# A change to a kernel

A Trainium2 kernel in raw Bass. Each change is traced through the code before it is run; then its result is given, and at the end why.

## The inputs

The reference program's inputs, by name, type and shape:

~~~text
x: float32 [8, 112, 256]
ctx_1024: float32 [8, 375, 256]
mask_BxS2_ik0: int32 [8, 375]
mask_BxS2_bk0: bool [8, 375]
mask_SxS2_bk1: bool [112, 375]
g_xattn: float32 [2]
g_ffn: float32 [2]
L0_xattn_w_q: float32 [256, 256]
L0_xattn_w_kv: float32 [256, 512]
L0_xattn_w_proj: float32 [256, 256]
L0_xattn_b_proj: float32 [256]
L0_xattn_g_x: float32 [256]
L0_xattn_b_x: float32 [256]
L0_xattn_g_kv: float32 [256]
L0_xattn_b_kv: float32 [256]
L0_ffn_clip_x: float32 [1]
L0_ffn_clip_down: float32 [1]
L0_ffn_w_gate: float32 [704, 256]
L0_ffn_w_up: float32 [704, 256]
L0_ffn_w_down: float32 [256, 704]
L1_xattn_Wq: float32 [256, 256]
L1_xattn_Wk: float32 [256, 256]
L1_xattn_Wv: float32 [256, 256]
L1_xattn_Wo: float32 [256, 256]
L1_xattn_bo: float32 [256]
L1_ffn_w_gate: float32 [704, 256]
L1_ffn_w_up: float32 [704, 256]
L1_ffn_w_down: float32 [256, 704]
~~~

## The kernel

This version passes the check below. Parts that the changes do not touch are left out, as marked.

~~~python
from contextlib import ExitStack
import concourse.bass as bass
from concourse import mybir
F32 = mybir.dt.float32
BF16 = mybir.dt.bfloat16
I32 = mybir.dt.int32
U32 = mybir.dt.uint32
U8 = mybir.dt.uint8
ALU = mybir.AluOpType
ACT = mybir.ActivationFunctionType
AX = mybir.AxisListType
NB, SQ, D = 8, 112, 256
SK, KC, KP = 375, 3, 125
H, HD = 16, 16
NF, FP, FC = 704, 768, 6
HALF = D // 128
GROUP = 4
NS = 3
STEPS = KC * (H // GROUP)
BLK = 16
WCOLS = FC * D
NBUF = 3
MW = -(-SK // 4)
EPS = 1e-5
QMAX = 127.0
SPLIT_TERMS = [(0, 0), (1, 0), (2, 0), (0, 1), (1, 1), (0, 2)]
ROWS_QK = HD * len(SPLIT_TERMS)
ROWS_S = ROWS_QK + 3
ROWS_T = ROWS_S + 3
# ... lines 30 to 32 left out
ROUND_INT = 1.5 * 2.0 ** 23
ROUND_FP4 = 2.0 ** 22
WHALF = FC * D // 2
# ... lines 36 to 38 left out
STAGE = {"T": "behind", "PV": "behind", "OUT": "behind", "S": "here", "A": "here", "K1": "ahead", "kh": "ahead",
# ... lines 40 to 42 left out
class Batch:
    def __init__(self, i, c):
        self.i, self.c = i, c
        self.n = i * NBUF + c
        self.buf = c % NBUF
        self.turn = i + c // NBUF
        self.reused = not isinstance(i, int) or c >= NBUF
    def shift(self, k):
        return Batch(self.i, self.c + k)
class Fp4Tiles:
    def __init__(self, step, steps, take, parts, n):
        self.step, self.steps, self.n = step, steps, n
        self.src, self.norm, self.const, self.grid = (take(parts, [n]) for _ in range(4))
# ... lines 56 to 59 left out
def steps(behind, here, ahead, far):
    exists = {"behind": behind, "here": here, "ahead": ahead, "far": far, "side": behind and far}
    for name in ORDER:
        kind = name.rstrip("0123456789")
        stage = STAGE.get(name, STAGE.get(kind, "side"))
        if exists[stage]:
            yield kind, int(name[len(kind):] or 0), stage
# ... lines 67 to 79 left out
def build_program(nc, a, out):
    ctx = ExitStack()
    with ctx:
        def sb(name, shape, dt=F32):
            return ctx.enter_context(nc.sbuf_tensor(name, shape, dt))
        def sem(name):
            return ctx.enter_context(nc.semaphore(name))
        psum = ctx.enter_context(nc.psum_tensor("psum", [128, 8, 512], F32))
        banks = [psum[:, i, :] for i in range(8)]
        s_bank, t_bank, pv_bank, prep = banks[0:3], banks[3:5], banks[5], banks[6:8]
        k_scr = nc.dram_tensor("k_scr", [NBUF, 3, D, SK], BF16).ap()
        q_scr = nc.dram_tensor("q_scr", [NBUF, 3, D, SQ], BF16).ap()
        keep_scr = nc.dram_tensor("keep_scr", [2, NB + 2, SK], BF16).ap()
        one_scr = nc.dram_tensor("one_scr", [2, H, SK], BF16).ap()
        fill_scr = nc.dram_tensor("fill_scr", [NB + 2, 3, SK], BF16).ap()
        x = sb("x", [SQ, NB + 1, D])
        ident = sb("ident", [128, 128])
        identb = sb("identb", [128, GROUP, 128], BF16)
# ... lines 98 to 102 left out
        x_stat = sb("x_stat", [SQ, NB, 6])
# ... lines 104 to 107 left out
        w_k = [sb(f"w_k{l}", [128, HALF, D]) for l in range(2)]
        w_v = [sb(f"w_v{l}", [128, HALF, D]) for l in range(2)]
# ... lines 110 to 112 left out
        w8 = [sb(f"w8_{n}", [128, WCOLS], BF16) for n in range(3)]
        wT1 = [sb(f"wT1_{n}", [128, WCOLS]) for n in range(3)]
        w8_max = sb("w8_max", [128, FC])
        w8_inv = sb("w8_inv", [128, FC])
# ... lines 117 to 123 stand in the diff
        w4_inv = sb("w4_inv", [128, WHALF // BLK])
        w4_tiny = sb("w4_tiny", [1, 2])
        ARENA = 27400
        arena = sb("arena", [128, ARENA])
        at = [0]
        def take(parts, dims, dt=F32):
            n = 1
            for d in dims:
                n *= d
            size = {F32: 1, I32: 1, U32: 1, BF16: 2, U8: 4}[dt]
            words = -(-n // size)
            words += words % 2
            v = arena[0:parts, at[0]:at[0] + words]
            at[0] += words
            assert at[0] <= ARENA, at[0]
            v = (v if dt == F32 else v.bitcast(dt))[:, 0:n]
            if len(dims) > 1:
                names = "abcd"[:len(dims)]
                v = v.rearrange(f"p ({' '.join(names)}) -> p {' '.join(names)}",
                                **{k: d for k, d in zip(names[1:], dims[1:])})
            return v
        craw = [take(128, [KC * D]) for _ in range(NBUF)]
        keepb = [take(128, [SK], BF16) for _ in range(NBUF)]
        xn = take(SQ, [D])
        ctxT0 = take(128, [HALF, SK])
        xT = take(128, [HALF, SQ])
        k32 = take(128, [HALF, SK])
        kr = take(128, [HALF, SK])
        kparts = take(128, [3, HALF, SK], BF16)
        q32 = take(128, [HALF, SQ])
# ... lines 154 to 162 stand in the diff
        oT = take(128, [GROUP, SQ])
        nmax = take(SQ, [H])
# ... lines 165 to 168 left out
        at[0] = PROLOGUE
# ... lines 170 to 176 left out
        m_int = take(NB + 2, [SK], I32)
        m_bytes = take(NB + 2, [MW], I32)
# ... lines 179 to 197 stand in the diff
        f_zq = take(SQ, [D])
        f_zT = take(128, [HALF, SQ])
# ... lines 200 to 203 left out
        x_loaded, ctx_loaded, small_loaded = sem("x_loaded"), [sem(f"ctx_loaded{i}") for i in range(2)], sem("small_loaded")
        w_o0_loaded = sem("w_o0_loaded")
        masks_loaded, w1_loaded = sem("masks_loaded"), sem("w1_loaded")
        ffn_w_loaded = [sem(f"ffn_w_loaded{l}") for l in range(2)]
        ident_ready, mask_rows_ready, mask_rows_stored = sem("ident_ready"), sem("mask_rows_ready"), sem("mask_rows_stored")
# ... lines 209 to 215 stand in the diff
        prologue_done, const_rows = sem("prologue_done"), [sem(f"const_rows{l}") for l in range(2)]
        const_step = sem("const_step")
        attn = []
        for l in range(2):
# ... lines 220 to 225 left out
                if l == 0 or n not in ("ctx_normed", "cT_mm", "cT0_ready", "cT1_ready")})
            for n in ("ctx_loaded", "rows_loaded"):
# ... lines 228 to 234 stand in the diff
        block = ctx.enter_context(nc.Block())
        @block.sync
        def _(sp):
# ... lines 238 to 248 left out
            sp.dma_start(one_scr[0], m_one).then_inc(one_stored, 16)
            sp.dma_start(one_scr[1], m_zero).then_inc(one_stored, 16)
            sp.wait_ge(mask_rows_ready, 1)
# ... lines 252 to 257 stand in the diff
                    if b.reused and l == 0:
# ... lines 259 to 278 stand in the diff
                                     q_scr[b.buf, part].rearrange("(h d) n -> d h n", d=HD)
                                     ).then_inc(s["rows_loaded"][b.buf], 16)
# ... lines 281 to 326 stand in the diff
            sp.wait_ge(y_stored, 16 * NB)
        @block.gpsimd
        def _(pool):
# ... lines 330 to 339 left out
            for l in range(2):
                s = attn[l]
                if l == 0:
                    pool.memset(w4_tiny[:, :], 0.0).then_inc(w4_ready, 1)
                    pool.wait_ge(prologue_done, 1)
                    pool.wait_ge(mask_rows_stored, 32)
# ... lines 346 to 355 stand in the diff
                    pool.wait_ge(s[resid], b.n + 1)
                    if b.reused or b.c:
                        pool.wait_ge(s[stored], b.n * 48)
                    pool.tensor_tensor(parts[:, 2], rest, parts[:, 1], ALU.subtract).then_inc(s[low], 1)
                def prepare(b):
                    split(b, q32, qparts, qr, "qh_ready", "qr_ready", "qm_ready", "ql_ready", "q_stored")
                    split(b, k32, kparts, kr, "kh_ready", "kr_ready", "km_ready", "kl_ready", "k_stored")
                def iteration(b, behind, here, ahead, far):
# ... lines 364 to 368 left out
                    if quantise_weights:
                        w = w4[b.c - 1][:, bass.ds(b.i * WHALF, WHALF)]
                        blocks, wide = w.rearrange("p (r n) -> p r n", n=BLK), [128, WHALF // BLK, BLK]
# ... lines 372 to 381 left out
                        pool.tensor_tensor(w, w4_const[:, :], w, ALU.subtract).then_inc(w4_pool, 1)
                        pool.wait_ge(w4_pool, b.n * 3)
# ... lines 384 to 391 stand in the diff
                    pool.wait_ge(g1["zT_mm"], m)
                pool.tensor_tensor(f_z.blocks(f_zq), f_z.blocks(f_z.grid), f_z.scale.unsqueeze(2).to_broadcast(f_z.wide), ALU.mult
# ... lines 394 to 410 left out
        def _(act):
# ... lines 412 to 418 left out
            for n, (dst, src) in enumerate(((lt[3][0:SQ, 0:NB], lt[2][0:SQ, 0:NB]), (lt[3][0:SQ, 0:NB], lt[2][0:SQ, 0:NB]),
                                            (lt[3][0:KP, :], lt[2][0:KP, :]))):
# ... lines 421 to 429 stand in the diff
                        act.activation(xT, bank[:, 0:HALF * SQ].rearrange("p (f n) -> p f n", f=HALF), ACT.Copy
                                       ).then_inc(s["xT_ready"], 1)
                    elif kind == "X" and l == 0:
                        act.wait_ge(s["cT_mm"], m.n * 2 + k + 1)
                        act.activation(ctxT0[:, k, :], bank[:, 0:SK], ACT.Copy).then_inc(s[f"cT{k}_ready"], 1)
                    elif kind == "Q":
                        act.wait_ge(s["q_mm"], m.n + 1)
                        if m.reused or m.c:
                            act.wait_ge(s["ql_ready"], m.n)
                        for f in range(HALF):
# ... lines 440 to 446 stand in the diff
                                       bank[0:KP, 0:D].rearrange("p (h d) -> p h d", h=H), ACT.Copy).then_inc(s["v_ready"], 1)
                    elif kind in ("kh", "qh"):
                        src, parts, name, halves = (k32, kparts, "k", HALF) if kind == "kh" else (q32, qparts, "q", HALF)
                        act.wait_ge(s[name + "32_ready"], (m.n + 1) * halves)
                        if m.reused or m.c:
                            act.wait_ge(s[name + "_stored"], m.n * 48)
                        act.activation(parts[:, 0], src, ACT.Copy).then_inc(s[name + "h_ready"], 1)
                    elif kind in ("km", "qm"):
                        src, parts, name = (kr, kparts, "k") if kind == "km" else (qr, qparts, "q")
                        act.wait_ge(s[name + "r_ready"], m.n + 1)
                        act.activation(parts[:, 1], src, ACT.Copy).then_inc(s[name + "m_ready"], 1)
# ... lines 458 to 464 stand in the diff
                            act.activation(nmT, s_bank[A_BANK][0:3 * H, :].bitcast(BF16)[:, 0:SQ], ACT.Copy).then_inc(s["nmT_ready"], 1)
                        elif kind == "T":
                            act.wait_ge(s["t_mm"], t.n * STEPS + k + 1)
                            act.activation(pr[k % 3], t_bank[k % 2][0:KP, 0:GROUP * SQ], ACT.Exp).then_inc(s["p_ready"], 1)
                        elif kind == "W" and k == 1 and l == 0:
                            act.wait_ge(w4_pool, b.n * 3 - 2)
                            act.wait_ge(ffn_w_loaded[1], 48)
# ... lines 472 to 490 stand in the diff
            act.activation(zT[:, 0, :], banks[0].bitcast(BF16)[:, 0:NB * SQ], ACT.Copy).then_inc(g0["zT0_ready"], 1)
            for n in range(2 * FC):
                act.wait_ge(g0["gate_mm"], n + 1)
                if n >= 2:
# ... lines 495 to 500 stand in the diff
            act.wait_ge(var_ready, 6)
# ... lines 502 to 526 left out
        def _(dve):
            count = [0]
            def chain(instruction):
                instruction.then_inc(step, 1)
                count[0] += 1
                dve.wait_ge(step, count[0])
# ... lines 533 to 595 left out
            def quantise_int8(n):
# ... lines 597 to 607 left out
                chain(last)
                chain(dve.tensor_scalar(w, w, -QMAX - 1.0, ROUND_INT, ALU.max, ALU.add))
# ... lines 610 to 616 stand in the diff
                            dve.wait_ge(s["kl_ready"], m.n)
                        dve.wait_ge(s["ctx_loaded"][m.buf], (m.turn + 1) * 32)
                        dve.scalar_tensor_tensor(k32[:, k, :], prep[BANK_OF[kind][k]][:, 0:SK], b_k[l][:, k:k + 1], keepb[m.buf],
                                                 ALU.add, ALU.mult).then_inc(s["k32_ready"], 1)
# ... lines 621 to 634 left out
                def iteration(b, behind, here, ahead, far):
                    t, m = b.shift(-1), b.shift(1)
                    for kind, k, stage in steps(behind, here, ahead, far):
# ... lines 638 to 696 left out
                        elif kind == "OUT":
                            dve.wait_ge(s["out_mm"], t.n + 1)
# ... lines 699 to 704 stand in the diff
                dve.memset(gm[0:1, 14:15], 0.0).then_inc(s["x_done"], 1)
# ... lines 706 to 726 stand in the diff
            def global_max(n, parts, scale_of, scale, inverse):
                dve.wait_ge(g0["colT_mm"], n + 1)
                dve.tensor_reduce(gm[0:1, 1:2], prep[1][0:1, 0:parts], AX.X, ALU.max).then_inc(g0["max_ready"], 1)
                dve.wait_ge(g0["bc_mm"], n + 1)
# ... lines 731 to 737 stand in the diff
            dve.tensor_reduce(gm[0:SQ, 0:1], z, AX.XY, ALU.max, apply_absolute_value=True).then_inc(g0["col_ready"], 1)
            global_max(0, SQ, gates[:, 4:5], gm[:, 2:3], gm[:, 3:4])
# ... lines 740 to 747 left out
            dve.tensor_copy(gm[0:1, 13:14], gm[0:1, 2:3]).then_inc(g0["diag_ready"], 1)
# ... lines 749 to 751 left out
            for n in range(2 * FC):
                f, hf = divmod(n, 2)
# ... lines 754 to 761 left out
            dve.tensor_reduce(gm[:, 0:1], gm[:, 4:4 + FC], AX.X, ALU.max).then_inc(g0["col_ready"], 1)
            global_max(1, 128, gates[:, 5:6], gm[:, 10:11], gm[:, 11:12])
            chain(dve.tensor_scalar(gm[:, 12:13], gm[:, 10:11], gates[:, 2:3], None, ALU.mult))
            dve.wait_ge(g0["sd_mm"], 1)
# ... lines 766 to 781 stand in the diff
                return x[:, bass.ds(b, 1), :].rearrange("p a n -> p (a n)")
            def quantise(chains, b, behind):
                done = {q.step: 0 for q, _ in chains}
# ... lines 785 to 848 left out
        def _(pe):
# ... lines 850 to 858 left out
            for kk in range(HALF):
# ... lines 860 to 875 stand in the diff
                    elif kind == "X" and l == 0:
                        if k == 0:
                            pe.wait_ge(s["ctx_normed"], m.n * KC + KC)
                            if m.reused or m.c:
                                pe.wait_ge(s["v_ready"], m.n * KC - 1)
                        else:
                            pe.wait_ge(s["cT0_ready"], m.n + 1)
                        for c in range(KC):
                            last = pe.transpose(bank[:, c * KP:(c + 1) * KP], craw[m.buf][0:KP, c * D + k * 128:c * D + k * 128 + 128], ident[0:KP, 0:KP])
                        last.then_inc(s["cT_mm"], 1)
                    elif kind == "Q":
                        pe.wait_ge(s["xT_ready"], m.n + 1)
                        for f in range(HALF):
                            for kk in range(HALF):
                                last = pe.matmul(bank[:, f * SQ:(f + 1) * SQ], w_q[l][:, kk, f * 128:f * 128 + 128], xT[:, kk, :],
# ... lines 891 to 904 stand in the diff
                        if k == 0:
                            pe.wait_ge(s["k32_ready"], (m.n + 1) * HALF)
# ... lines 907 to 913 stand in the diff
                    t, m = b.shift(-1), b.shift(1)
                    for kind, k, stage in steps(behind, here, ahead, far):
# ... lines 916 to 919 left out
                        elif kind == "S":
# ... lines 921 to 931 left out
                            dst = s_bank[k % NS][0:SQ, 0:SK]
# ... lines 933 to 948 left out
                        elif kind == "PV":
                            c, g = divmod(k, H // GROUP)
                            pe.wait_ge(s["p_ready"], t.n * STEPS + k + 1)
                            if k == 0:
                                pe.wait_ge(s["o_ready"], t.n + 1)
                                pe.wait_ge(s["v_ready"], (t.n + 1) * KC)
                            for j in range(GROUP):
                                last = pe.matmul(pv_bank[32 * j:32 * j + 32, g * SQ:(g + 1) * SQ], vx[t.buf][:, c, GROUP * g + j, :],
                                                 pr[k % 3][:, j * SQ:(j + 1) * SQ], start=c == 0 and g == 0, stop=c == KC - 1,
# ... lines 958 to 963 stand in the diff
                            for g in range(GROUP):
                                last = pe.matmul(s_bank[OUT_BANK][0:SQ, 0:D], oT[:, g, :], w_o[l][:, g, :], start=g == 0, stop=g == GROUP - 1)
                            last.then_inc(s["out_mm"], 1)
                        elif stage in ("ahead", "far"):
                            prep_step(kind, k, m if stage == "ahead" else b.shift(2))
                if l:
# ... lines 970 to 980 stand in the diff
                pe.transpose(prep[1][0:1, 0:parts], gm[0:parts, 0:1], ident[0:parts, 0:parts]).then_inc(g0["colT_mm"], 1)
                pe.wait_ge(g0["max_ready"], n + 1)
# ... lines 983 to 1001 stand in the diff
                    last = pe.transpose(banks[kk].bitcast(BF16)[:, b * SQ:(b + 1) * SQ], zq[:, b, kk * 128:kk * 128 + 128],
                                        identb[0:SQ, 0, 0:SQ])
                last.then_inc(g0["zT_mm"], 1)
            pe.wait_ge(g0["diag_ready"], 1)
# ... lines 1006 to 1011 left out
            for n in range(2 * FC):
                f, hf = divmod(n, 2)
                if n >= 3:
                    pe.wait_ge(g0["h_ready"], n - 2)
                for w, name, off in ((0, "gate_mm", 0), (1, "up_mm", 1)):
                    for kk in range(HALF):
# ... lines 1018 to 1026 stand in the diff
                    last = pe.matmul(banks[b % 4][0:SQ, 0:D], hq[:, f, b * SQ:(b + 1) * SQ], wT0[2][:, f * D:(f + 1) * D],
                                     start=f == 0, stop=f == FC - 1)
                last.then_inc(g0["down_mm"], 1)
# ... lines 1030 to 1036 left out
            def ffn_iteration(b, behind, here, ahead, far):
# ... lines 1038 to 1058 left out
                if behind:
                    pe.wait_ge(g1["hT_ready"], 2 * b)
                    for f in range(FC):
                        last = pe.matmul(banks[7][0:SQ, 0:D], f_hT[:, f, :], wT1[2][:, f * D:(f + 1) * D], start=f == 0, stop=f == FC - 1)
# ... lines 1063 to 1081 stand in the diff
    from concourse.bass_utils import run_bass_kernel_spmd
    v = {k: np.asarray(t) for k, t in inputs.items()}
# ... lines 1084 to 1124 left out
~~~

## The check

Each version is built for the chip and then run in the instruction-level simulator with its race detector on. The run must end, and the outputs must be finite and agree with the reference within bounds. A version can fail by a data race, a semaphore race, a deadlock, NaN or inf, wrong values, a read of memory that it has not written, or a refusal by the build. The simulator fills memory that was never written with NaN and refuses most reads of bytes that still belong to an earlier tile. The race detector takes semaphore waits and drains, with what follows from them, as order. Queue order serves between TensorE's matmuls and transposes, except in the row-tile case below; on another engine it does not order a compute instruction's write after an earlier compute instruction's read, whatever the distance. It also counts as data races, when nothing orders them, two engines on one PSUM bank and 32-partition quadrant, reads included; two matmuls from different row tiles of one tiling mode into one bank and quadrant; and two Pool instructions in which different Q7 cores both read or both write the same 16 partitions, the cores being counted from each operand's start partition. A wait on an engine's compute instruction covers its earlier compute instructions. Most reads of SBUF or PSUM bytes last written under another tensor's name are refused, padding included.

## Change 1, to the kernel above

~~~diff
--- before.py
+++ after.py
@@ -117,7 +117,7 @@
         s_w0 = [sb(f"s_w0_{n}", [128, FC]) for n in range(3)]
         maskqk = sb("maskqk", [SQ, SK], BF16)
         carrier = sb("carrier", [1, NS])
-        gm = sb("gm", [128, 16])
+        gm = sb("gm", [128, 20])
         w4 = [sb(f"w4_{n}", [128, WCOLS]) for n in range(3)]
         w4_const = sb("w4_const", [128, WHALF])
         w4_scale = sb("w4_scale", [128, WHALF // BLK])
@@ -154,9 +154,13 @@
         qr = take(128, [HALF, SQ])
         qparts = take(128, [3, HALF, SQ], BF16)
         PROLOGUE = at[0]
-        kx = [take(128, [H, SK], BF16) for _ in range(NBUF)]
-        qx = [take(128, [H, SQ], BF16) for _ in range(NBUF)]
-        vx = [take(KP, [KC, H, 2 * HD]) for _ in range(NBUF)]
+        kx, qx, vx = [None] * NBUF, [None] * NBUF, [None] * NBUF
+        for i in (0, 2, 1):
+            kx[i] = take(128, [H, SK], BF16)
+            qx[i] = take(128, [H, SQ], BF16)
+            vx[i] = take(KP, [KC, H, 2 * HD])
+            if i == 0:
+                FFN = at[0]
         pr = [take(KP, [GROUP * SQ]) for _ in range(3)]
         rden = take(128, [GROUP * SQ])
         rdup = take(128, [GROUP * SQ])
@@ -179,19 +183,23 @@
         m_keep = take(NB + 2, [SK])
         m_rows = take(NB + 2, [5, SK], BF16)
         mqk_bytes = take(SQ, [MW], I32)
-        at[0] = 0
+        at[0] = FFN
+        wT0 = [take(128, [WCOLS], BF16) for n in range(3)]
+        assert at[0] <= FFN + H * SK // 2
+        at_z = at[0]
         z = take(SQ, [NB, D])
         zr = take(SQ, [NB, D])
+        at[0] = at_z
+        hT = take(128, [FC, NB * SQ])
+        at_z = at[0]
         zq = take(SQ, [NB, D], BF16)
+        at[0] = at_z
+        hq = take(128, [FC, NB * SQ], BF16)
         zT = take(128, [HALF, NB * SQ], BF16)
-        hT = take(128, [FC, NB * SQ])
-        hr = take(128, [FC, NB * SQ])
-        hq = take(128, [FC, NB * SQ], BF16)
         sil = [take(128, [NB * SQ // 2]) for _ in range(2)]
         yt = [take(SQ, [D]) for _ in range(2)]
         sd_bc = take(SQ, [D])
         diag = take(128, [HALF, 128])
-        wT0 = [take(128, [WCOLS], BF16) for n in range(3)]
         at[0] = 0
         f_z = Fp4Tiles("zstep", Z_STEPS, take, SQ, D)
         f_h = Fp4Tiles("hstep", H_STEPS, take, SQ, NF)
@@ -209,7 +217,8 @@
         step = sem("vector_step")
         gexp_ready, var_ready, std_ready = sem("gexp_ready"), sem("var_ready"), sem("std_ready")
         w0_scaled, bias_mm, bias_ready = sem("w0_scaled"), sem("bias_mm"), sem("bias_ready")
-        wq_ready, wT_mm, wT_ready = sem("wq_ready"), sem("wT_mm"), sem("wT_ready")
+        wq_ready = sem("wq_ready")
+        wT_mm, wT_ready = [sem(f"wT_mm{l}") for l in range(2)], [sem(f"wT_ready{l}") for l in range(2)]
         one_row, one_stored, ones_beside_v = sem("one_row"), sem("one_stored"), [sem(f"ones_beside_v{l}") for l in range(2)]
         w4_step, w4_scaled, w4_abs, w4_const_ready = sem("w4_step"), sem("w4_scaled"), sem("w4_abs"), sem("w4_const_ready")
         w4_pool, w4_ready = sem("w4_pool"), sem("w4_ready")
@@ -228,7 +237,7 @@
                 attn[l][n] = [sem(f"{n}{i}_{l}") for i in range(NBUF)]
         g0 = {n: sem(f"ffn0_{n}") for n in ("col_ready", "colT_mm", "max_ready", "bc_mm", "zq_ready", "zT_mm",
                                             "zT0_ready", "zT1_ready", "gate_mm", "up_mm", "sil_ready", "h_ready", "hq_ready",
-                                            "down_mm", "y_done", "diag_ready", "sd_mm")}
+                                            "down_mm", "y_done", "diag_ready", "sd_mm", "hclip_ready", "hq_rest_ready")}
         g1 = {n: sem(f"ffn1_{n}") for n in ("pad_ready", "zstep", "zq_ready", "zT_mm", "zT_ready", "gate_mm", "up_mm", "sil_ready",
                                             "hstep", "habs_ready", "hqa_ready", "hqb_ready", "hT_mm", "hT_ready", "down_mm", "y_ready")}
         y_stored = sem("y_stored")
@@ -252,6 +261,29 @@
             sp.dma_start(keep_scr.rearrange("l b n -> b l n"), m_rows[:, 0:2, :]).then_inc(mask_rows_stored, 16)
             sp.dma_start(fill_scr, m_rows[:, 2:5, :]).then_inc(mask_rows_stored, 16)
             sp.wait_ge(mask_rows_stored, 32)
+            def load_context(l, b):
+                s = attn[l]
+                src = a["ctx_T" if l else "ctx_n"][bass.ds(b.n, 1)].rearrange("a p n -> p (a n)")
+                dst = craw[b.buf][:, 0:HALF * SK] if l else craw[b.buf][0:KP, :]
+                sp.dma_start(dst, src).then_inc(s["ctx_loaded"][b.buf], 16)
+                sp.dma_start(keepb[b.buf], keep_scr[l, bass.ds(b.n, 1), :].to_broadcast([128, SK])
+                             ).then_inc(s["ctx_loaded"][b.buf], 16)
+            def store_keys(s, b):
+                for part, split in enumerate(("kh_ready", "km_ready", "kl_ready")):
+                    sp.wait_ge(s[split], b.n + 1)
+                    sp.dma_start(k_scr[b.buf, part].rearrange("(f p) n -> p f n", f=HALF),
+                                 kparts[:, part]).then_inc(s["k_stored"], 16)
+            def place_keys(s, b):
+                sp.wait_ge(s["k_stored"], (b.n + 1) * 48)
+                for g, (_, part) in enumerate(SPLIT_TERMS):
+                    sp.dma_start(kx[b.buf][HD * g:HD * g + HD],
+                                 k_scr[b.buf, part].rearrange("(h d) n -> d h n", d=HD)
+                                 ).then_inc(s["rows_loaded"][b.buf], 16)
+            def constant_rows(l, i):
+                sp.dma_start(kx[i][ROWS_QK:ROWS_T], one_scr[0:1].to_broadcast(
+                    [ROWS_T - ROWS_QK, H, SK])).then_inc(const_rows[l], 16)
+                sp.dma_start(qx[i][ROWS_QK:ROWS_T], one_scr[l:l + 1, :, 0:SQ].to_broadcast(
+                    [ROWS_T - ROWS_QK, H, SQ])).then_inc(const_rows[l], 16)
             for l in range(2):
                 s = attn[l]
                 def load(b):
@@ -259,20 +291,13 @@
                         sp.wait_ge(s["k32_ready"], (b.n - 2) * HALF)
                     elif b.reused:
                         sp.wait_ge(s["v_mm"], (b.n - 2) * KC)
-                    src = a["ctx_T" if l else "ctx_n"][bass.ds(b.n, 1)].rearrange("a p n -> p (a n)")
-                    dst = craw[b.buf][:, 0:HALF * SK] if l else craw[b.buf][0:KP, :]
-                    sp.dma_start(dst, src).then_inc(s["ctx_loaded"][b.buf], 16)
-                    sp.dma_start(keepb[b.buf], keep_scr[l, bass.ds(b.n, 1), :].to_broadcast([128, SK])
-                                 ).then_inc(s["ctx_loaded"][b.buf], 16)
-                def spread(b):
+                    load_context(l, b)
+                def store_queries(b):
                     for part, split in enumerate(("qh_ready", "qm_ready", "ql_ready")):
                         sp.wait_ge(s[split], b.n + 1)
                         sp.dma_start(q_scr[b.buf, part].rearrange("(f p) n -> p f n", f=HALF),
                                      qparts[:, part]).then_inc(s["q_stored"], 16)
-                    for part, split in enumerate(("kh_ready", "km_ready", "kl_ready")):
-                        sp.wait_ge(s[split], b.n + 1)
-                        sp.dma_start(k_scr[b.buf, part].rearrange("(f p) n -> p f n", f=HALF),
-                                     kparts[:, part]).then_inc(s["k_stored"], 16)
+                def place_queries(b):
                     sp.wait_ge(s["q_stored"], (b.n + 1) * 48)
                     for g, (part, _) in enumerate(SPLIT_TERMS):
                         sp.dma_start(qx[b.buf][HD * g:HD * g + HD],
@@ -281,46 +306,57 @@
                     if l == 0:
                         sp.dma_start(kx[b.buf][ROWS_QK:ROWS_S], fill_scr[bass.ds(b.n, 1)].rearrange("a r n -> r a n")
                                      .to_broadcast([3, H, SK])).then_inc(s["rows_loaded"][b.buf], 16)
-                    sp.wait_ge(s["k_stored"], (b.n + 1) * 48)
-                    for g, (_, part) in enumerate(SPLIT_TERMS):
-                        sp.dma_start(kx[b.buf][HD * g:HD * g + HD],
-                                     k_scr[b.buf, part].rearrange("(h d) n -> d h n", d=HD)
-                                     ).then_inc(s["rows_loaded"][b.buf], 16)
+                def spread(b):
+                    store_queries(b)
+                    store_keys(s, b)
+                    place_queries(b)
+                    place_keys(s, b)
                 def iteration(b, behind, here, ahead, far):
                     if far:
                         load(b.shift(3))
                     if ahead:
                         spread(b.shift(1))
+                    if here and not ahead and l == 0:
+                        for n in range(NB, NB + 2):
+                            sp.wait_ge(s["ctx_loaded"][n % NBUF], (n // NBUF + 1) * 32)
+                        sp.wait_ge(s["k32_ready"], NB * HALF + 1)
+                        for n in range(NBUF):
+                            load_context(1, Batch(0, n))
                     if here:
                         sp.wait_ge(s["nmT_ready"], b.n + 1)
                         for part in range(3):
                             sp.dma_start(qx[b.buf][ROWS_S + part:ROWS_S + part + 1],
                                          nmT[part * H:(part + 1) * H, :]).then_inc(s["nmx_loaded"], 16)
-                if l:
-                    sp.wait_ge(g0["y_done"], NB)
-                load(Batch(0, 0))
-                load(Batch(0, 1))
-                load(Batch(0, 2))
                 if l == 0:
+                    for n in range(NBUF):
+                        load(Batch(0, n))
                     for n in range(3):
                         sp.dma_start(wT1[n][:, :], a[f"ffn0_{n}"]).then_inc(ffn_w_loaded[0], 16)
                     sp.wait_ge(one_stored, 32)
                     sp.wait_ge(prologue_done, 1)
-                for i in range(NBUF):
-                    sp.dma_start(kx[i][ROWS_QK:ROWS_T], one_scr[0:1].to_broadcast(
-                        [ROWS_T - ROWS_QK, H, SK])).then_inc(const_rows[l], 16)
-                    sp.dma_start(qx[i][ROWS_QK:ROWS_T], one_scr[l:l + 1, :, 0:SQ].to_broadcast(
-                        [ROWS_T - ROWS_QK, H, SQ])).then_inc(const_rows[l], 16)
+                    constant_rows(l, 0)
+                else:
+                    sp.wait_ge(attn[0]["t_mm"], (NB - 1) * STEPS)
+                    constant_rows(l, 0)
+                    store_keys(s, Batch(0, 0))
+                    place_keys(s, Batch(0, 0))
+                    sp.wait_ge(g0["y_done"], NB)
+                constant_rows(l, 1)
+                constant_rows(l, 2)
                 if l == 0:
                     for t, n in ((w_q[1], "w_q1"), (w_k[1], "w_k1"), (w_v[1], "w_v1"), (w_o[1], "w_o1")):
                         sp.dma_start(t[:, :, :], a[n]).then_inc(w1_loaded, 16)
                     for n in range(3):
                         sp.dma_start(w4[n][:, :], a[f"ffn1_{n}"]).then_inc(ffn_w_loaded[1], 16)
                 sp.wait_ge(const_rows[l], 16 * 2 * NBUF)
-                spread(Batch(0, 0))
+                if l == 0:
+                    spread(Batch(0, 0))
+                else:
+                    store_queries(Batch(0, 0))
+                    place_queries(Batch(0, 0))
                 pipeline(sp, iteration)
-                for n in range(NB, NB + 2):
-                    sp.wait_ge(s["ctx_loaded"][n % NBUF], (n // NBUF + 1) * 32)
+            for n in range(NB, NB + 2):
+                sp.wait_ge(attn[1]["ctx_loaded"][n % NBUF], (n // NBUF + 1) * 32)
             with sp.Fori(0, NB) as b:
                 sp.wait_ge(g1["y_ready"], b + 1)
                 sp.dma_start(out[:, bass.ds(b, 1), :], f_o[:, bass.ds(b, 1), :]).then_inc(y_stored, 16)
@@ -346,10 +382,10 @@
                     pool.wait_ge(one_stored, 32)
                 else:
                     pool.wait_ge(g0["y_done"], NB)
-                for i in range(NBUF):
+                for i in range(l, NBUF):
                     pool.memset(vx[i][:, :, :, HD:], 1.0).then_inc(const_step, 1)
                 pool.memset(nparts, 0.0).then_inc(ones_beside_v[l], 1)
-                def split(b, whole, parts, rest, high, resid, mid, low, stored):
+                def split(b, whole, parts, rest, high, resid, mid, low, stored, s=s):
                     pool.wait_ge(s[high], b.n + 1)
                     pool.tensor_tensor(rest, whole, parts[:, 0], ALU.subtract).then_inc(s[resid], 1)
                     pool.wait_ge(s[mid], b.n + 1)
@@ -384,8 +420,15 @@
                         carry()
                         pool.tensor_tensor(blocks, blocks, w4_scale[:, :].unsqueeze(2).to_broadcast(wide), ALU.mult
                                            ).then_inc(w4_ready, 1)
-                prepare(Batch(0, 0))
+                if l == 0:
+                    prepare(Batch(0, 0))
+                else:
+                    split(Batch(0, 0), q32, qparts, qr, "qh_ready", "qr_ready", "qm_ready", "ql_ready", "q_stored")
                 pipeline(pool, iteration)
+                if l == 0:
+                    pool.wait_ge(s["kl_ready"], NB)
+                    pool.wait_ge(s["k_stored"], NB * 48)
+                    split(Batch(0, 0), k32, kparts, kr, "kh_ready", "kr_ready", "km_ready", "kl_ready", "k_stored", attn[1])
             def rescale_z(m, first):
                 pool.wait_ge(g1["zstep"], (m + 1) * Z_STEPS)
                 if not first:
@@ -421,9 +464,17 @@
                 act.wait_ge(var_ready, n + 1)
                 act.activation(dst, src, ACT.Sqrt).then_inc(std_ready, 1)
             act.wait_ge(bias_ready, 1)
+            def copy_weights(layer):
+                for n, (m, lo, cols, bank, _) in enumerate(weight_units(layer)):
+                    act.wait_ge(wT_mm[layer], n + 1)
+                    if layer == 0:
+                        act.activation(wT0[m][:, lo:lo + cols], banks[bank].bitcast(BF16)[:, 0:cols], ACT.Copy).then_inc(wT_ready[layer], 1)
+                    else:
+                        act.activation(wT1[m][:, lo:lo + cols], banks[bank][:, 0:cols], ACT.Copy).then_inc(wT_ready[layer], 1)
             def attention(l):
                 s = attn[l]
-                def prep_step(kind, k, m):
+                def prep_step(kind, k, m, l=l):
+                    s = attn[l]
                     bank = prep[BANK_OF.get(kind, (0,) * 4)[k]]
                     if kind == "QX":
                         act.wait_ge(s["xT_mm"], m.n + 1)
@@ -440,7 +491,7 @@
                             act.activation(q32[:, f, :], bank[:, f * SQ:(f + 1) * SQ], ACT.Identity, bias=b_q[l][:, f:f + 1],
                                            scale=float(HD) ** -0.5).then_inc(s["q32_ready"], 1)
                     elif kind == "V":
-                        if k == 0 and m.c == 0:
+                        if k == 0 and m.c == l:
                             act.wait_ge(ones_beside_v[l], 1)
                         act.wait_ge(s["v_mm"], m.n * KC + k + 1)
                         act.activation(vx[m.buf][:, k, :, 0:HD],
@@ -458,7 +509,12 @@
                 def iteration(b, behind, here, ahead, far):
                     t, m = b.shift(-1), b.shift(1)
                     for kind, k, stage in steps(behind, here, ahead, far):
-                        if kind == "A":
+                        if kind == "OUT" and l == 0 and not here:
+                            act.wait_ge(s["k_stored"], NB * 48)
+                            for name, j in (("kh", 0), ("V", 0), ("V", 1), ("V", 2), ("km", 0)):
+                                prep_step(name, j, Batch(0, 0), 1)
+                            copy_weights(0)
+                        elif kind == "A":
                             act.wait_ge(s["nmT_mm"], b.n + 1)
                             if b.reused or b.c:
                                 act.wait_ge(s["nmx_loaded"], b.n * 48)
@@ -472,19 +528,10 @@
                             act.activation(w4_const[:, :], w4[b.c - 1][:, bass.ds(b.i * WHALF, WHALF)], ACT.Abs).then_inc(w4_abs, 1)
                         elif stage in ("ahead", "far"):
                             prep_step(kind, k, m if stage == "ahead" else b.shift(2))
-                for c in range(2):
-                    for kind, k, stage in steps(False, False, c == 1, False):
-                        prep_step(kind, k, Batch(0, 0))
-                    for kind, k, stage in steps(False, False, False, True):
-                        prep_step(kind, k, Batch(0, c))
+                for kind, k, m in first_steps(l):
+                    prep_step(kind, k, m)
                 pipeline(act, iteration)
             attention(0)
-            for n, (layer, m, lo, cols, src) in enumerate(weight_units()):
-                act.wait_ge(wT_mm, n + 1)
-                if layer == 0:
-                    act.activation(wT0[m][:, lo:lo + cols], banks[n % 7].bitcast(BF16)[:, 0:cols], ACT.Copy).then_inc(wT_ready, 1)
-                else:
-                    act.activation(wT1[m][:, lo:lo + cols], banks[n % 7][:, 0:cols], ACT.Copy).then_inc(wT_ready, 1)
             act.wait_ge(var_ready, 4)
             act.activation(lt[3][0:SQ, 0:NB], lt[2][0:SQ, 0:NB], ACT.Sqrt).then_inc(std_ready, 1)
             act.wait_ge(g0["zT_mm"], 1)
@@ -495,6 +542,11 @@
                     act.wait_ge(g0["h_ready"], n - 1)
                 act.activation(sil[n % 2], banks[2 * (n % 3)][:, 0:NB * SQ // 2], ACT.Silu,
                                scale=s_w0[0][:, n // 2:n // 2 + 1]).then_inc(g0["sil_ready"], 1)
+            copy_weights(1)
+            for q in range(1, 4):
+                cols = slice(q * 2 * SQ, (q + 1) * 2 * SQ)
+                act.wait_ge(g0["hclip_ready"], q)
+                act.activation(hq[:, :, cols], hT[:, :, cols], ACT.Copy, bias=-ROUND_INT).then_inc(g0["hq_rest_ready"], 1)
             act.wait_ge(var_ready, 5)
             act.activation(lt[3][0:SQ, 0:NB], lt[2][0:SQ, 0:NB], ACT.Sqrt).then_inc(std_ready, 1)
             attention(1)
@@ -610,7 +662,8 @@
                 dve.tensor_scalar(w8[n][:, :], w, ROUND_INT, None, ALU.subtract).then_inc(wq_ready, 1)
             def attention(l):
                 s = attn[l]
-                def prep_step(kind, k, m):
+                def prep_step(kind, k, m, l=l):
+                    s = attn[l]
                     if kind == "K":
                         dve.wait_ge(s["k_mm"], m.n * HALF + k + 1)
                         if m.reused or m.c:
@@ -699,6 +752,13 @@
                             xt = x[:, bass.ds(t.n, 1), :].rearrange("p a n -> p (a n)")
                             dve.scalar_tensor_tensor(xt, s_bank[OUT_BANK][0:SQ, 0:D], gates[0:SQ, l:l + 1], xt,
                                                      ALU.mult, ALU.add).then_inc(s["x_done"], 1)
+                            dve.wait_ge(s["x_done"], t.n + 2)
+                            dve.memset(gm[0:1, 14:15], 0.0)
+                            dve.bn_stats(x_stat[:, bass.ds(t.n, 1), :].rearrange("p a n -> p (a n)"), xt)
+                            if l == 0 and here and not ahead:
+                                dve.wait_ge(s["k32_ready"], NB * HALF + 1)
+                                for j in range(HALF):
+                                    prep_step("K", j, Batch(0, 0), 1)
                         elif stage in ("ahead", "far"):
                             prep_step(kind, k, m if stage == "ahead" else b.shift(2))
                 dve.memset(gm[0:1, 15:16], 0.0).then_inc(s["o_ready"], 1)
@@ -706,21 +766,15 @@
                 for c in range(2):
                     for k in range(1 + KC):
                         normalise(Batch(0, c), k)
-                for c in range(2):
-                    for kind, k, stage in steps(False, False, c == 1, False):
-                        prep_step(kind, k, Batch(0, 0))
-                    if c == 1 and l == 0:
+                for kind, k, m in first_steps(l):
+                    if kind == "X" and k == 0 and m.c == 1 and l == 0:
                         quantise_int8(0)
-                    for kind, k, stage in steps(False, False, False, True):
-                        prep_step(kind, k, Batch(0, c))
+                    prep_step(kind, k, m)
                 if l == 0:
                     quantise_int8(1)
                 pipeline(dve, iteration)
-            def token_norms(done, count, n_std):
-                dve.wait_ge(done, count)
-                for b in range(NB):
-                    last = dve.bn_stats(x_stat[:, b, :], x[:, b, :])
-                chain(last)
+            def token_norms(n_std):
+                chain(dve.memset(gm[0:1, 12 + n_std:13 + n_std], 0.0))
                 moments(x_stat[:, :, :], SQ, NB, ln_m[:, 0:NB], ve)
                 dve.wait_ge(std_ready, n_std)
                 chain(dve.reciprocal(ln_r[:, 0:NB], lt[3][0:SQ, 0:NB]))
@@ -731,7 +785,7 @@
                 chain(dve.tensor_scalar(scale, prep[1][:, 1:2], scale_of, 1.0 / QMAX, ALU.mult, ALU.mult))
                 chain(dve.reciprocal(inverse, scale))
             attention(0)
-            token_norms(attn[0]["x_done"], NB + 1, 4)
+            token_norms(4)
             for b in range(NB):
                 last = dve.tensor_scalar(z[:, b, :], x[:, b, :], ln_m[:, b:b + 1], ln_r[:, b:b + 1], ALU.subtract, ALU.mult)
             chain(last)
@@ -766,16 +820,24 @@
             dve.tensor_scalar(sd_bc, banks[6][0:SQ, 0:D], gm[0:SQ, 12:13], None, ALU.mult)
             for q in range(4):
                 cols = slice(q * 2 * SQ, (q + 1) * 2 * SQ)
-                chain(dve.tensor_scalar(hr[:, :, cols], hT[:, :, cols], gm[:, 11:12], QMAX, ALU.mult, ALU.min))
-                chain(dve.tensor_scalar(hT[:, :, cols], hr[:, :, cols], -QMAX - 1.0, ROUND_INT, ALU.max, ALU.add))
-                dve.tensor_scalar(hq[:, :, cols], hT[:, :, cols], ROUND_INT, None, ALU.subtract).then_inc(g0["hq_ready"], 1)
+                chain(dve.tensor_scalar(hT[:, :, cols], hT[:, :, cols], gm[:, 11:12], QMAX, ALU.mult, ALU.min))
+                last = dve.tensor_scalar(hT[:, :, cols], hT[:, :, cols], -QMAX - 1.0, ROUND_INT, ALU.max, ALU.add)
+                if q:
+                    last.then_inc(g0["hclip_ready"], 1)
+                else:
+                    chain(last)
+                    dve.tensor_scalar(hq[:, :, cols], hT[:, :, cols], ROUND_INT, None, ALU.subtract).then_inc(g0["hq_ready"], 1)
             for b in range(NB):
                 dve.wait_ge(g0["down_mm"], b + 1)
                 chain(dve.tensor_tensor(yt[b % 2], banks[b % 4][0:SQ, 0:D], sd_bc, ALU.mult))
                 dve.tensor_tensor(x[:, b, :], x[:, b, :], yt[b % 2], ALU.add).then_inc(g0["y_done"], 1)
-            token_norms(g0["y_done"], NB, 5)
+                if b:
+                    dve.bn_stats(x_stat[:, b - 1, :], x[:, b - 1, :])
+            dve.wait_ge(g0["y_done"], NB)
+            dve.bn_stats(x_stat[:, NB - 1, :], x[:, NB - 1, :])
+            token_norms(5)
             attention(1)
-            token_norms(attn[1]["x_done"], NB + 1, 6)
+            token_norms(6)
             dve.memset(f_hq, 0.0).then_inc(g1["pad_ready"], 1)
             dve.wait_ge(g1["pad_ready"], 1)
             def tokens(b):
@@ -860,16 +922,31 @@
                 last = pe.matmul(banks[1][0:32, 0:D], bv_col[:, kk, :], w_raw[:, kk, 3 * D:4 * D], start=kk == 0, stop=kk == HALF - 1)
             last.then_inc(bias_mm, 1)
             pe.wait_ge(ident_ready, 5)
+            def transpose_weights(layer, first, last_unit):
+                units = list(weight_units(layer))
+                for n in range(first, last_unit):
+                    m, lo, cols, bank, blocks = units[n]
+                    reuse = 4 if layer == 0 else 6
+                    if n >= reuse:
+                        pe.wait_ge(wT_ready[layer], n - reuse + 1)
+                    for j, c in enumerate(blocks):
+                        if layer == 0:
+                            last = pe.transpose(banks[bank].bitcast(BF16)[:, 128 * j:128 * j + 128], w8[m][:, c:c + 128], identb[:, 0, :])
+                        else:
+                            last = pe.transpose(banks[bank][:, 128 * j:128 * j + 128], w4[m][:, c:c + 128], ident[:, :])
+                    last.then_inc(wT_mm[layer], 1)
             def attention(l):
                 s = attn[l]
-                def ctxT(m):
-                    return craw[m.buf][:, 0:HALF * SK].rearrange("p (f n) -> p f n", f=HALF) if l else ctxT0
-                def prep_step(kind, k, m):
+                def prep_step(kind, k, m, l=l):
+                    s = attn[l]
+                    ctxT = craw[m.buf][:, 0:HALF * SK].rearrange("p (f n) -> p f n", f=HALF) if l else ctxT0
                     bank = prep[BANK_OF.get(kind, (0,) * 4)[k]]
                     if kind == "QX":
                         pe.wait_ge(s["xn_ready"], m.n + 1)
                         if m.reused or m.c:
                             pe.wait_ge(s["v_ready"], m.n * KC)
+                        elif l:
+                            pe.wait_ge(s["v_ready"], KC)
                         for f in range(HALF):
                             last = pe.transpose(bank[:, f * SQ:(f + 1) * SQ], xn[:, f * 128:f * 128 + 128], ident[0:SQ, 0:SQ])
                         last.then_inc(s["xT_mm"], 1)
@@ -891,14 +968,16 @@
                                                  start=kk == 0, stop=kk == HALF - 1)
                         last.then_inc(s["q_mm"], 1)
                     elif kind == "K":
-                        if k == 1:
+                        if l and not m.reused and m.c == 0:
+                            pe.wait_ge(s["ctx_loaded"][m.buf], 32)
+                        elif k == 1:
                             pe.wait_ge(s["q32_ready"], (m.n + 1) * HALF)
                         elif l == 0:
                             pe.wait_ge(s["cT1_ready"], m.n + 1)
                         else:
                             pe.wait_ge(s["ctx_loaded"][m.buf], (m.turn + 1) * 32)
                         for kk in range(HALF):
-                            last = pe.matmul(bank[:, 0:SK], w_k[l][:, kk, k * 128:k * 128 + 128], ctxT(m)[:, kk, :],
+                            last = pe.matmul(bank[:, 0:SK], w_k[l][:, kk, k * 128:k * 128 + 128], ctxT[:, kk, :],
                                              start=kk == 0, stop=kk == HALF - 1)
                         last.then_inc(s["k_mm"], 1)
                     elif kind == "V":
@@ -907,7 +986,7 @@
                         elif k == 2:
                             pe.wait_ge(s["v_ready"], m.n * KC + 1)
                         for kk in range(HALF):
-                            last = pe.matmul(bank[0:KP, 0:D], ctxT(m)[:, kk, k * KP:(k + 1) * KP], w_v[l][:, kk, :],
+                            last = pe.matmul(bank[0:KP, 0:D], ctxT[:, kk, k * KP:(k + 1) * KP], w_v[l][:, kk, :],
                                              start=kk == 0, stop=kk == HALF - 1)
                         last.then_inc(s["v_mm"], 1)
                 def iteration(b, behind, here, ahead, far):
@@ -958,6 +1037,19 @@
                                                  skip_group_check=True)
                             last.then_inc(s["pv_mm"], 1)
                         elif kind == "OUT":
+                            if l == 0 and here and not ahead:
+                                pe.wait_ge(w1_loaded, 64)
+                                pe.wait_ge(s["k32_ready"], NB * HALF + 1)
+                                pe.wait_ge(s["q32_ready"], (NB + 1) * HALF)
+                                for j in range(HALF):
+                                    prep_step("K", j, Batch(0, 0), 1)
+                            if l == 0 and not here:
+                                for j in range(KC):
+                                    prep_step("V", j, Batch(0, 0), 1)
+                                pe.wait_ge(wq_ready, 3)
+                                pe.wait_ge(s["nmT_ready"], NB)
+                                pe.wait_ge(attn[1]["v_ready"], KC)
+                                transpose_weights(0, 0, 6)
                             pe.wait_ge(s["o_ready"], t.n + 2)
                             if not here:
                                 pe.wait_ge(s["x_done"], b.n)
@@ -970,11 +1062,8 @@
                     pe.wait_ge(w1_loaded, 64)
                 else:
                     pe.wait_ge(w0_scaled, 2 * 3)
-                for c in range(2):
-                    for kind, k, stage in steps(False, False, c == 1, False):
-                        prep_step(kind, k, Batch(0, 0))
-                    for kind, k, stage in steps(False, False, False, True):
-                        prep_step(kind, k, Batch(0, c))
+                for kind, k, m in first_steps(l):
+                    prep_step(kind, k, m)
                 pipeline(pe, iteration)
             def global_max(n, parts):
                 pe.wait_ge(g0["col_ready"], n + 1)
@@ -983,19 +1072,8 @@
                 pe.matmul(prep[1][:, 1:2], ones[0:1, :], gm[0:1, 1:2], start=True, stop=True).then_inc(g0["bc_mm"], 1)
             attention(0)
             pe.wait_ge(attn[0]["x_done"], NB + 1)
-            pe.wait_ge(wq_ready, 3)
-            pe.wait_ge(w4_ready, 7)
-            for n, (layer, m, lo, cols, blocks) in enumerate(weight_units()):
-                if n >= 7:
-                    pe.wait_ge(wT_ready, n - 6)
-                for j, c in enumerate(blocks):
-                    if layer == 0:
-                        last = pe.transpose(banks[n % 7].bitcast(BF16)[:, 128 * j:128 * j + 128], w8[m][:, c:c + 128], identb[:, 0, :])
-                    else:
-                        last = pe.transpose(banks[n % 7][:, 128 * j:128 * j + 128], w4[m][:, c:c + 128], ident[:, :])
-                last.then_inc(wT_mm, 1)
+            pe.wait_ge(wT_ready[0], 6)
             global_max(0, SQ)
-            pe.wait_ge(wT_ready, len(list(weight_units())))
             pe.wait_ge(g0["zq_ready"], 1)
             for kk in range(HALF):
                 for b in range(NB):
@@ -1018,9 +1096,17 @@
                         last = pe.matmul(banks[2 * (n % 3) + off][:, 0:NH], wT0[w][:, kk * FP + f * 128:kk * FP + f * 128 + 128],
                                          zT[:, kk, hf * NH:(hf + 1) * NH], start=kk == 0, stop=kk == HALF - 1)
                     last.then_inc(g0[name], 1)
+            pe.wait_ge(w4_ready, 7)
+            pe.wait_ge(g0["h_ready"], 2 * FC - 1)
+            transpose_weights(1, 0, 4)
             global_max(1, 128)
+            transpose_weights(1, 4, 11)
+            pe.wait_ge(wT_ready[1], 11)
             for b in range(NB):
-                pe.wait_ge(g0["hq_ready"], b // 2 + 1)
+                if b < 2:
+                    pe.wait_ge(g0["hq_ready"], 1)
+                else:
+                    pe.wait_ge(g0["hq_rest_ready"], b // 2)
                 if b >= 4:
                     pe.wait_ge(g0["y_done"], b - 3)
                 for f in range(FC):
@@ -1063,19 +1149,27 @@
                     last.then_inc(g1["down_mm"], 1)
             transpose_z(0)
             tiles_pipeline(pe, ffn_iteration)
-def weight_units():
-    for l in range(2):
-        for m in range(3):
-            per = 6 if l == 0 else 3 if m < 2 else 4
-            blocks = []
-            if m < 2:
-                for kk in range(HALF):
-                    blocks += [f * D + kk * 128 for f in range(FC)]
-            else:
-                for f in range(FC):
-                    blocks += [hf * FP + f * 128 for hf in range(HALF)]
-            for u in range(0, len(blocks), per):
-                yield l, m, u * 128, per * 128, blocks[u:u + per]
+def first_steps(l):
+    for stages in ((False, False, False, True), (False, False, True, False)):
+        for kind, k, _ in steps(*stages):
+            if l == 0 or kind not in ("K", "kh", "km", "V"):
+                yield kind, k, Batch(0, 0)
+    for kind, k, _ in steps(False, False, False, True):
+        yield kind, k, Batch(0, 1)
+def weight_units(layer):
+    n = 0
+    for m in range(3):
+        per = 6 if layer == 0 else 3 if m < 2 else 4
+        blocks = []
+        if m < 2:
+            for kk in range(HALF):
+                blocks += [f * D + kk * 128 for f in range(FC)]
+        else:
+            for f in range(FC):
+                blocks += [hf * FP + f * 128 for hf in range(HALF)]
+        for u in range(0, len(blocks), per):
+            yield m, u * 128, per * 128, (0, 1, 6, 7)[n % 4] if layer == 0 else n % 6, blocks[u:u + per]
+            n += 1
 def kernel(**inputs):
     import numpy as np
     import concourse.bacc as bacc
~~~

### Trace

1. Hunks in order.
   - `gm` grows to 20 columns.
   - `kx`, `qx`, `vx` are allocated in order 0, 2, 1, with `FFN` marked after set 0.
   - The layer-0 FFN tiles move to `FFN`, with `z`/`zr` under `hT` and `zq` under `hq`; `hr` goes.
   - `wT_mm` and `wT_ready` split per layer; `hclip_ready` and `hq_rest_ready` are new.
   - SP gets helpers, an early layer-1 context load and early keys for layer-1 batch 0.
   - Pool skips the `vx[0]` memset in layer 1 and splits the early keys.
   - ACT gets `copy_weights`, early `kh`/`V`/`km`, and three quarters of `hq`.
   - DVE gets early `K`, and `bn_stats` inside the loops.
   - PE gets early `K`/`V` and weight transposes.
   - `first_steps` and `weight_units(layer)` are new.

2. Arena words from `FFN`. One set is kx 3000 + qx 896 + vx 1536 = 5432, so set 2 is 0–5432 and set 1 is 5432–10864. Then come `pr` to 12208, `rden` to 12656, `rdup` to 13104, then `oT`. The FFN takes wT0 0–2304, hT 2304–7680, hq 7680–10368, zT to 11264, sil to 12160, yt to 12672, sd_bc to 12928 and diag to 13184. So diag reaches 80 words into `oT`. Set 0, `kparts`, `k32` and `craw` lie outside, and the FFN stays within the area that `oT` already occupied.

3. Are z, hT, zq, hq safe in one place? `z` and `zr` feed `zq`; PE transposes `zq` after `zq_ready`, ACT and DVE make one half of `zT` each, and PE raises `up_mm`. `hT` is written from those results, hence after all reads of `z`. `hq` follows the same chain. The tiles over `pr`, `rdup` and `oT` are written after the last `out_mm`, which follows PV and the reads of `oT`. Closed.

4. `wT0` is written earlier, in the last trip (b=8), inside `kx[2]`. Batch 5 used slot 2; batch 8 would be next, but `spread(b.shift(1))` stops at batch 7, slot 1. ACT waits `wT_mm[0]`, and PE's earlier reads of `kx[2]` precede that increment. Closed.

5. Early context. In trip 7 SP waits `ctx_loaded` for batches 8 (slot 2, 96) and 9 (slot 0, 128), then `k32_ready` 17 (eight batches of two, plus K0 of batch 8). That K0 follows the context transposes of batch 8, so `craw` and `keepb` have been consumed. Batch 9's data has no printed reader: two batches are normalised up front and the far step serves b+2, ending at 8.

6. Early K. PE in trip 7 waits `w1_loaded` 64, `k32_ready` 17, `q32_ready` 18, and `ctx_loaded` 32 in layer 1. Both prep banks are thereby evacuated. DVE waits `k32_ready` 17 and `k_mm`, then overwrites `k32`. Could Pool still read batch 7's `k32`? Batch 8's K0 waited `kl_ready` 8, so no. PE issues K before its output matmul and DVE serves it after `out_mm`; no cycle.

7. Early splits. ACT waits `k_stored` 384 before `kparts[:, 0]`; Pool waits `kl_ready` 8 and `k_stored` 384, then `kh_ready` 1 on `attn[1]` through the new `s` argument. ACT's `km` waits `kr_ready`, Pool's low part waits `km_ready`. ACT's order kh, V0, V1, V2, km matches PE's V (`k32_ready` 2, then `v_ready` 1 for V2). `vx[0]` was last read by PV of batch 6, ahead of V on PE, and `v_mm` covers it.

8. Skipped memset: the ones in `vx[0]` survive, since set 0 is outside the FFN. Batch 0's V on ACT no longer waits `ones_beside_v[1]`; is the `nparts` memset still ordered before its users? Pool's later query split covers it: `ql_ready`, SP store, `rows_loaded`, PE scores, then DVE. Batch 1's V does wait, since `m.c == 1`, covering `vx[1]` and `vx[2]`.

9. Early key rows. SP waits layer-0 `t_mm` for batches 0–6, which ends the reads of `kx[0]`, `qx[0]`, and, through `rows_loaded`, of `k_scr[0]`. Constant rows 96–101 and key rows 0–95 are disjoint. `const_rows` still totals 96 before the wait, and the queries are issued after it.

10. Layer-0 transposes: 6 units on banks 0, 1, 6, 7, 0, 1, with the wait at n=4 for `wT_ready` 1. Banks 6 and 7 are free by `v_ready` 3; `nmT_ready` 8 follows the last use of scores in banks 0 and 1. Is `OUT_BANK` 0 or 1? Its definition is left out, as is the place of `quantise_int8(2)`, whose `wq_ready` 3 is now awaited inside trip 8. Neither printed line shows a fault. PE waits `wT_ready[0]` 6 before bank 7 is reused.

11. Layer-1 transposes: 4+4+3 = 11 units on banks n%6. Units 0–3 follow `h_ready` 11, which covers gate trips 0–10 (trip 10 used banks 2 and 3; trip 11 uses 4 and 5). Units 4 and 5 follow `col_ready`, after trip 11. Unit 6 waits `wT_ready` 1. ACT copies after its last `sil`, and PE waits 11 before the down matmuls. No wait closes a loop.

12. `hq`. DVE makes quarter 0; ACT makes 1–3 after `hclip_ready` 1, 2, 3. PE waits `hq_ready` 1 for batches 0 and 1, then `hq_rest_ready` b//2: 1 for batch 2, 3 for batch 7. The value is ROUND_INT plus an integer, and the Trainium skill gives ACT's affine as fp32 with one rounding, so subtracting is exact. The in-place DVE steps cover identical elements and are chained.

13. `bn_stats`. In attention it waits `x_done` t+2 (the start gives 1, batch t gives t+2). In the FFN, `chain` of batch b covers the update of batch b-1, and the last waits `y_done` 8. `token_norms` chains a memset on gm column 16, 17 or 18, within 20, covering the last statistics. The Trainium skill warns that the DRAIN alone does not order such reads; a wait does here each time.

14. `first_steps` keeps the former order: far 0, ahead 0, far 1. Layer 1 drops K, kh, km, V for batch 0 only, on every engine, and QX then waits `v_ready` 3, already given. The five-field unpacking of `weight_units` agrees in both users.

15. Weighing: the riskiest new access is the early write of `k32` and `kparts` while layer 0 drains, closed by `kl_ready` 8 and `k_stored` 384. The residual risk is the hidden bank number and quantiser position. No fault was found, so the forecast is a pass.

Verdict before the run: it passes the check (chance of passing: 77 in 100).

### Result

The version failed with a data race.

~~~text
PsumBankConflict: PSUM bank conflict (core 0): Activation READ(psum) and the earlier PE WRITE(psum) both use PSUM bank 6, partitions 0-31, and nothing orders them: the earlier instruction is PE instruction #1348 and engine Activation is only synchronized with PE instructions through #1346.
Prior Instruction I-5429 :  PE Matmult out=[dt.float32@psum_set+3184:[[4096, 128], [1, 112]]] in=[dt.float32@ident_set:[[128, 112], [1, 112]], dt.float32@arena_set+2996:[[27400, 112], [1, 128]]] start_tensor_calc=True stop_tensor_calc=True is_transpose=True tile_size=(128, 128) tile_position=(0, 0)  update:S[xT_mm_1]++1
Current Instruction I-1449 : ACT Activation wait:S[q_mm_1]>=1 out=[dt.float32@arena_set+6724:[[27400, 128], [1, 112]]] in=[dt.float32@psum_set+3072:[[4096, 128], [1, 112]], dt.float32@b_q1_set:[[2, 128], [1, 1]], 0.25, 0] func=ActivationFunctionType.Identity  update:S[q32_ready_1]++1
~~~

## Trying a fix

The message gives PE #1348 as the second `QX` transpose (offset 3184 = bank 6 + 112, `xT_mm_1++`). ACT's `Q` read of bank 6 is ordered only through #1346, by `q_mm_1` 1. So #1347 and #1348 are batch 1's transposes, issued after batch 0's four `Q` matmuls. Batch 1's `QX` waits `v_ready` 3. Formerly batch 0's K1 waited `q32_ready` 2 and V followed, so `v_ready` 3 implied that bank 6 had been evacuated. The early V and the filter in `first_steps` give that count in layer 0's tail. A repair must put both ACT reads of batch 0's query bank before batch 1's `QX`: `q32_ready` at `HALF` on PE. Later batches still have K1 and V between. K1's explicit wait, `ql_ready` and the store waits need no mending.

~~~diff
--- before.py
+++ after.py
@@ -946,4 +946,6 @@
                         if m.reused or m.c:
                             pe.wait_ge(s["v_ready"], m.n * KC)
+                            if l and not m.reused and m.c == 1:
+                                pe.wait_ge(s["q32_ready"], HALF)
                         elif l:
                             pe.wait_ge(s["v_ready"], KC)
~~~

ACT raises `q32_ready` after each of its two reads of bank 6, so the count 2 puts both before batch 1's transposes. ACT reaches them after batch 0's `Q` matmuls, which PE has already issued, so no cycle forms. No buffer or count changes. The remaining risk is a second fault later in layer 1, in left-out lines that relied on the old place of K and V; the printed waits show none. Chance of passing: 85 in 100.

The patched version passed the check.

The run confirms that PE's wait for `q32_ready` at `HALF` closes the reported conflict and that no other fault shows in the simulator; the patched version was not run on a chip. It cures the fault. It gives up only the overlap of batch 1's `QX` with ACT's copies of batch 0's query result, which was the race itself. All of the early work stays. The printed lines show no other place to mend.

## Why change 1 failed

The rule that decides the case is the check's: two engines may not use one PSUM bank and 32-partition quadrant unless something orders them.

Before the change two things protected these lines: K1's own `q32_ready` wait, ahead of batch 1's `QX` on PE, and ACT's order, which put batch 0's V copies after its Q copies.

A chip could be harmed where the two overlap in time: the Trainium skill's PSUM page gives a TensorE write against a ScalarE read of one bank and quadrant as an error in which the reader mostly gets wrong data.

The trace in hindsight. Step 14 went wrong in its conclusion, not in its facts. The former order is kept, as it says, and "QX then waits `v_ready` 3, already given" is true. It noticed that the wait was already met and took that as harmless. It never asked what the wait had protected, and it did not say which batch's `QX` it meant; batch 1's `QX` waits the same 3 through `m.n * KC`. Step 15 then placed the risk elsewhere, in `k32`, `kparts`, a hidden bank number and the quantiser's position.

Listing the waits removed with the four dropped kinds, then running batch 1's `QX` by hand, would have shown the missing order. Which bank each kind takes is left out, but `prep` has only two, and the `QX` wait itself marks the reuse.

Batches from 2 on stay covered, since the preceding batch's V still follows its Q on ACT. The patched version therefore needs its new wait for batch 1 alone.

To carry over. When work is hoisted ahead of a pipeline, for each later wait on its semaphore ask which earlier instructions of the signalling engine that count used to cover, and whether the hoisted increment still follows them; do the same for waits inside the steps that were dropped.
